# A change to a kernel

A Trainium2 kernel in Tile for eight cores. Each change is traced through the code before it is run; then its result is given, and at the end why.

## The inputs

From the reference program:

~~~python
kernel_name = 'mk_seq_preln_d1_jaxref_r8_81d390'
~~~

The reference program's inputs, by name, type and shape, before any split over the cores:

~~~text
L0_attn_x: bfloat16 [16, 256, 128]
L0_attn_Wq: bfloat16 [128, 128]
L0_attn_Wk: bfloat16 [128, 128]
L0_attn_Wv: bfloat16 [128, 128]
L0_attn_Wo: bfloat16 [128, 128]
L0_ffn_Wg: bfloat16 [128, 8]
L0_ffn_W1: bfloat16 [8, 128, 512]
L0_ffn_b1: bfloat16 [8, 512]
L0_ffn_W2: bfloat16 [8, 512, 128]
L0_ffn_b2: bfloat16 [8, 128]
L0_ffn_Ws1: bfloat16 [128, 512]
L0_ffn_bs1: bfloat16 [512]
L0_ffn_Ws2: bfloat16 [512, 128]
L0_ffn_bs2: bfloat16 [128]
~~~

## The kernel

This version passes the check below.

~~~python
import ml_dtypes
import numpy as np
from concourse import bass, mybir
F32 = mybir.dt.float32
BF = mybir.dt.bfloat16
AF = mybir.ActivationFunctionType
ALU = mybir.AluOpType
AX = mybir.AxisListType
ALL = ("core_a", "core_b", "hbm")
def input_shard_spec():
    return {"L0_attn_x": (ALL, None, None)}
def _consts():
    o = np.arange(128)
    same = (o[:, None] // 8) == (o[None, :] // 8)
    ident = np.eye(128)
    cen = ident - same / 8.0
    keep = o[None, :] % 8 != 7
    last = (o[:, None] % 8 == 7) & same
    cqm = cen * keep
    ckm = (ident - last) * keep
    bs = same & (o[None, :] % 8 == 7)
    tri = o[:, None] <= o[None, :]
    iota = np.broadcast_to(np.repeat(np.arange(1, 65), 8), (128, 512))
    hm = np.stack([o // 8 == i for i in range(16)], axis=1)
    ca = np.concatenate([cqm, cen, ckm, ident, bs], axis=1).astype(ml_dtypes.bfloat16)
    cb = np.concatenate([tri, iota], axis=1).astype(ml_dtypes.bfloat16)
    return ca, cb, hm.astype(np.float32)
def kernel(tc, ins, outs):
    with tc.manual_schedule():
        _body(tc, ins, outs)
def _body(tc, ins, outs):
    nc = tc.nc
    x = ins["L0_attn_x"]
    out = outs[0]
    ca_np, cb_np, hm_np = _consts()
    ca_d = nc.inline_tensor(ca_np, name="ca_d")
    cb_d = nc.inline_tensor(cb_np, name="cb_d")
    hm_d = nc.inline_tensor(hm_np, name="hm_d")
    pe, act, dve, pool = nc.tensor, nc.scalar, nc.vector, nc.gpsimd
    with tc.sbuf_pool(name="cst", bufs=1) as cst, tc.sbuf_pool(name="wk", bufs=2) as wk, tc.psum_pool(
        name="ps", bufs=1
    ) as ps:
        x_sb = cst.tile([128, 4, 128], BF, name="x_sb")
        xr = x.rearrange("b (p j) e -> p b j e", j=2)
        wraw = cst.tile([128, 4, 128], BF, name="wraw")
        ca = cst.tile([128, 640], BF, name="ca")
        cb = cst.tile([128, 640], BF, name="cb")
        hm = cst.tile([128, 16], F32, name="hm")
        w1 = cst.tile([128, 9, 512], BF, name="w1")
        wl = cst.tile([9, 512], BF, name="wl")
        nwl = nc.dram_tensor("nwl", [9, 512], BF)
        w2 = cst.tile([128, 8, 4, 128], BF, name="w2")
        ws2 = cst.tile([128, 4, 128], BF, name="ws2")
        wg = cst.tile([128, 8], BF, name="wg")
        wgl = cst.tile([128, 8], BF, name="wgl")
        b2c = cst.tile([9, 128], BF, name="b2c")
        half = cst.tile([128, 2], F32, name="half")
        ebase = cst.tile([128, 16], F32, name="ebase")
        wz = cst.tile([128, 512], BF, name="wz")
        neg1 = cst.tile([128, 2], F32, name="neg1")
        junk = cst.tile([128, 1], F32, name="junk")
        def rows(ap):
            return ap.partition_broadcast(128)
        W1, Ws1, Wg = ins["L0_ffn_W1"], ins["L0_ffn_Ws1"], ins["L0_ffn_Wg"]
        nc.sync.dma_start(out=x_sb[:, 0:2, :], in_=xr[:, 0])
        act.dma_start(out=wraw[:, 0, :], in_=ins["L0_attn_Wq"][:, :])
        nc.sync.dma_start(out=ca[:], in_=ca_d[:])
        act.dma_start(out=wraw[:, 1, :], in_=ins["L0_attn_Wk"][:, :])
        nc.sync.dma_start(out=hm[:], in_=hm_d[:])
        act.dma_start(out=wraw[:, 2, :], in_=ins["L0_attn_Wv"][:, :])
        nc.sync.dma_start(out=x_sb[:, 2:4, :], in_=xr[:, 1])
        act.dma_start(out=wraw[:, 3, :], in_=ins["L0_attn_Wo"][:, :])
        nc.sync.dma_start(out=cb[:], in_=cb_d[:])
        nc.sync.dma_start(out=wg[:], in_=Wg[:, :])
        nc.sync.dma_start(out=wgl[:], in_=rows(Wg[127, :]))
        nc.sync.dma_start(out=wl[0:8, :], in_=W1[:, 127, :])
        nc.sync.dma_start(out=wl[8:9, :], in_=Ws1[127:128, :])
        nc.sync.dma_start(out=ws2[:], in_=ins["L0_ffn_Ws2"].rearrange("(f c) h -> f c h", c=4))
        nc.sync.dma_start(out=b2c[0:8, :], in_=ins["L0_ffn_b2"][:, :])
        nc.sync.dma_start(out=b2c[8:9, :], in_=ins["L0_ffn_bs2"].rearrange("(c h) -> c h", c=1))
        nc.sync.dma_start(out=w1[127:128, 0:8, :], in_=ins["L0_ffn_b1"].rearrange("(c e) f -> c e f", c=1))
        nc.sync.dma_start(out=w1[127:128, 8, :], in_=ins["L0_ffn_bs1"].rearrange("(c f) -> c f", c=1))
        nc.sync.dma_start(out=w1[0:127, 8, :], in_=Ws1[0:127, :])
        def load_w1(lo, n):
            nc.sync.dma_start(out=w1[0:127, lo : lo + n, :], in_=W1[lo : lo + n, 0:127, :].rearrange("e h f -> h e f"))
        def load_w1l(lo, n):
            pool.dma_start(
                out=w1[0:127, lo : lo + n, :], in_=nwl[lo : lo + n, :].partition_broadcast(127), accum_op=ALU.add, max_dma_last_dim=4096
            )
        def load_w2(lo, n):
            nc.sync.dma_start(
                out=w2[:, lo : lo + n], in_=ins["L0_ffn_W2"][lo : lo + n].rearrange("e (f c) h -> f e c h", c=4)
            )
        cen, ident, bsm = ca[:, 128:256], ca[:, 384:512], ca[:, 512:640]
        tri, iota = cb[:, 0:128], cb[:, 128:640].rearrange("p (c e) -> p c e", e=8)
        def pm(shape, dt=F32):
            return ps.tile(shape, dt, name="pm", tag="pm", bufs=2)
        def sc_tile(shape, name):
            return ps.tile(shape, F32, name=name, tag="sc", bufs=2)
        dve.memset(wz[:], 0.0)
        pool.memset(half[:], -0.5)
        pool.memset(neg1[:], -1.0)
        va = [cst.tile([128, 2, 16, 9], BF, name=f"va{b}") for b in range(2)]
        xl2 = [cst.tile([128, 2, 128], BF, name=f"xl2_{b}") for b in range(2)]
        cwb = [cst.tile([128, 2, 9], BF, name=f"cwb{b}") for b in range(2)]
        for b in range(2):
            pool.memset(va[b][:, :, :, 8:9], 1.0)
            pool.memset(xl2[b][:, :, 127:128], 1.0)
            pool.memset(cwb[b][:, :, 8:9], 0.1)
        pool.memset(ebase[:], float(np.e))
        def warm(dst, n, cols=512):
            for _ in range(n):
                pe.matmul(dst[:, 0:cols], wz[:, 0:128], wz[:, 0:cols], start=True, stop=True)
        warmup = sc_tile([128, 1024], "warmup")
        warm(warmup, 8)
        wqk = cst.tile([128, 4, 128], BF, name="wqk")
        wvo = cst.tile([128, 2, 128], BF, name="wvo")
        wqd, wqc, wkc, wkd = (wqk[:, i, :] for i in range(4))
        wvt, wot = wvo[:, 0, :], wvo[:, 1, :]
        def ln_stats(srcs, rs, mv):
            st = wk.tile([128, 2, 6], F32, name="st")
            for j in range(2):
                dve.bn_stats(st[:, j, :], srcs[j])
            for j in range(2):
                dve.bn_aggr(mv[:, j, :], st[:, j, :])
            dve.tensor_scalar_add(rs[:], mv[:, :, 1], 1e-5)
            pool.tensor_tensor(rs[:], rs[:], half[:], op=ALU.pow)
        def ln_apply(dst, src, rs, mv, j):
            dve.tensor_scalar(dst, src, mv[:, j, 0:1], rs[:, j : j + 1], op0=ALU.subtract, op1=ALU.mult)
        QA = {}
        KM = [cst.tile([128, 16, 256], BF, name=f"km{b}") for b in range(2)]
        dve.memset(KM[0][:, 10:16, :], 0.0)
        QKV = {}
        def qkv(b):
            rs = wk.tile([128, 2], F32, name="rs")
            mv = wk.tile([128, 2, 2], F32, name="mv")
            ln_stats([x_sb[:, 2 * b + j, :] for j in range(2)], rs, mv)
            if b == 0:
                dve.memset(KM[1][:, 8:10, :], 0.0)
                pw = pm([128, 4, 128])
                pe.matmul(pw[:, 0:2, :].rearrange("p a b -> p (a b)"), wraw[:, 0, :], ca[:, 0:256], start=True, stop=True)
                pe.matmul(pw[:, 2:4, :].rearrange("p a b -> p (a b)"), wraw[:, 1, :], ca[:, 128:384], start=True, stop=True)
                act.copy(wqk[:], pw[:])
            yield
            xln = wk.tile([128, 2, 128], BF, name="xln")
            pt = pm([128, 256], BF)
            for j in range(2):
                ln_apply(xln[:, j, :], x_sb[:, 2 * b + j, :], rs, mv, j)
                pe.transpose(pt[:, j * 128 : (j + 1) * 128], xln[:, j, :], ident)
            xt = wk.tile([128, 256], BF, name="xt")
            dve.tensor_copy(xt[:], pt[:])
            if b == 0:
                pw2 = pm([128, 2, 128])
                for i in range(2):
                    pe.matmul(pw2[:, i, :], wraw[:, 2 + i, :], ident, start=True, stop=True)
                act.copy(wvo[:], pw2[:])
            yield
            pc = pm([128, 2, 256])
            for i, w in enumerate((wqc, wkc)):
                pe.matmul(pc[:, i, :], w, xt[:], start=True, stop=True)
            if b == 0:
                warm(warmup, 2)
            yield
            if b == 0:
                pa = [pm([128, 256]), ps.tile([128, 256], F32, name="pab", tag="py")]
            else:
                pat = pm([128, 2, 256])
                pa = [pat[:, i, :] for i in range(2)]
            sq = wk.tile([128, 2, 256], BF, name="sq")
            for i in (1, 0):
                act.activation(sq[:, i, :], pc[:, i, :], AF.Square, scale=float(1 / np.sqrt(7.0)))
            for i, w in ((1, wkd), (0, wqd)):
                pe.matmul(pa[i][:], w, xt[:], start=True, stop=False)
                pe.matmul(pa[i][:], bsm, sq[:, i, :], start=False, stop=True)
            if b == 0:
                warm(warmup, 3)
            qa = wk.tile([128, 256], BF, name="qa")
            km = KM[b]
            ka = wk.tile([128, 256], BF, name="ka")
            QA[b] = qa
            def mask(h):
                dve.tensor_scalar_mul(km[:, h, :], ka[:], hm[:, h : h + 1])
            if b == 0:
                act.copy(ka[:], pa[1][:])
            else:
                dve.tensor_copy(ka[:], pa[1][:])
            dve.tensor_copy(qa[:], pa[0][:])
            nd = 10 if b == 0 else 8
            if b == 0:
                for h in range(6):
                    mask(h)
            for h in range(nd, 16):
                nc.sync.dma_start(out=km[8 * h : 8 * h + 8, h, :], in_=ka[8 * h : 8 * h + 8, :])
            if b == 0:
                load_w1(0, 4)
                load_w1(4, 4)
                load_w1l(8, 1)
                load_w1l(0, 4)
                load_w1l(4, 4)
            else:
                load_w2(0, 4)
                load_w2(4, 4)
            yield
            p = pm([128, 2, 128])
            for j in range(2):
                pe.matmul(p[:, j, :], xt[:, j * 128 : (j + 1) * 128], wvt, start=True, stop=True)
            if b == 1:
                for h in range(4):
                    mask(h)
            dve.tensor_copy(va[b][:, :, :, 0:8], p[:].rearrange("p j (h d) -> p j h d", d=8))
            yield
            for h in range(6 if b == 0 else 4, nd):
                mask(h)
            yield
        def scores(b, s):
            sc = sc_tile([128, 2, 2, 256], "sc")
            for r in range(2):
                for kc in range(2):
                    pe.matmul(
                        sc[:, r, kc, :], KM[b][:, 2 * s + r, kc * 128 : kc * 128 + 128], QA[b][:], start=True, stop=True
                    )
            return sc
        def pv_mm(po, pt, b, s):
            for r in range(2):
                h = 2 * s + r
                for qc in range(2):
                    for kc in range(2):
                        pe.matmul(
                            po[:, qc, h, :],
                            pt[:, r, kc, qc * 128 : qc * 128 + 128],
                            va[b][:, kc, h, :],
                            start=kc == 0,
                            stop=kc == 1,
                        )
        def advance(gens, n=1):
            for _ in range(n):
                while gens:
                    try:
                        next(gens[0])
                        break
                    except StopIteration:
                        gens.pop(0)
        SC = {}
        def attn(b, gens, pace, pre=(0,) * 8, dummy=(0,) * 8):
            pob = ps.tile([128, 1024], F32, name="pob", tag="py")
            po = pob[:, 0:288].rearrange("p (q h d) -> p q h d", q=2, d=9)
            for s in range(8):
                g = 8 * b + s
                pt = wk.tile([128, 2, 2, 256], BF, name="pt", bufs=3)
                act.activation(pt[:], SC.pop(g)[:], AF.Exp, scale=0.125)
                for _ in range(pre[s]):
                    next(gens[0])
                if g + 2 < 16:
                    SC[g + 2] = scores((g + 2) // 8, (g + 2) % 8)
                pv_mm(po, pt, b, s)
                warm(pob[:, 512:1024], dummy[s])
                advance(gens, pace[s])
            return po, pob
        def norm(b, po):
            rc = wk.tile([128, 2, 16], F32, name="rc")
            dve.reciprocal(rc[:], po[:, :, :, 8])
            on = wk.tile([128, 2, 16, 8], BF, name="on")
            dve.tensor_tensor(
                on[:], po[:, :, :, 0:8], rc[:].unsqueeze(3).to_broadcast([128, 2, 16, 8]), op=ALU.mult
            )
            return on
        OT, XRES, XT2, XG, GT, CWT = {}, {}, {}, {}, {}, {}
        def route(b, on, split_dve):
            pt = pm([128, 256], BF)
            for j in range(2):
                pe.transpose(pt[:, j * 128 : (j + 1) * 128], on[:, j].rearrange("p h d -> p (h d)"), ident)
            ot = wk.tile([128, 256], BF, name="ot")
            OT[b] = ot
            dve.tensor_copy(ot[:], pt[:])
            yield
            p = pm([128, 2, 128])
            for j in range(2):
                pe.matmul(p[:, j, :], ident, x_sb[:, 2 * b + j, :], start=True, stop=False)
                pe.matmul(p[:, j, :], ot[:, j * 128 : (j + 1) * 128], wot, start=False, stop=True)
            rs = wk.tile([128, 2], F32, name="rs")
            mv = wk.tile([128, 2, 2], F32, name="mv")
            ln_stats([p[:, j, :] for j in range(2)], rs, mv)
            xres = cst.tile([128, 2, 128], F32, name=f"xres{b}")
            XRES[b] = xres
            dve.tensor_copy(xres[:], p[:])
            yield
            pt = pm([128, 256], BF)
            for j in range(2):
                ln_apply(xl2[b][:, j, 0:127], xres[:, j, 0:127], rs, mv, j)
                pe.transpose(pt[:, j * 128 : (j + 1) * 128], xl2[b][:, j, :], ident)
            xt2 = cst.tile([128, 256], BF, name=f"xt2{b}")
            XT2[b] = xt2
            dve.tensor_copy(xt2[:], pt[:])
            yield
            pl = pm([128, 2, 8])
            for t in range(2):
                pe.matmul(pl[:, t, :], xt2[:, t * 128 : (t + 1) * 128], wg[:], start=True, stop=True)
            mx = wk.tile([128, 2, 8], F32, name="mx")
            for t in range(2):
                dve.max(mx[:, t, :], pl[:, t, :])
            mk = wk.tile([128, 2, 8], BF, name="mk")
            dve.tensor_tensor(mk[:], pl[:], mx[:, :, 1:2].to_broadcast([128, 2, 8]), op=ALU.is_ge)
            mkw = wk.tile([128, 2, 8], F32, name="mkw")
            pool.tensor_scalar_add(mkw[:], mk[:], 1e-9)
            ex = wk.tile([128, 2, 8], F32, name="ex")
            dve.tensor_tensor(ex[:], pl[:], mx[:, :, 0:1].to_broadcast([128, 2, 8]), op=ALU.subtract)
            yield
            pp = pm([128, 2, 8])
            pe.matmul(
                pp[:].rearrange("p j e -> p (j e)"), tri, mk[:].rearrange("p j e -> p (j e)"), start=True, stop=True
            )
            sl = wk.tile([128, 2, 8], BF, name="sl")
            dve.tensor_tensor(sl[:], pp[:], mk[:], op=ALU.mult)
            g = cst.tile([128, 2, 64, 8], BF, name=f"g{b}")
            xg = cst.tile([128, 8, 2, 64], BF, name=f"xg{b}")
            XG[b] = xg
            for j in range(2):
                dve.tensor_tensor(
                    g[:, j], iota, sl[:, j, :].unsqueeze(1).to_broadcast([128, 64, 8]), op=ALU.is_equal
                )
            yield
            pge = []
            for j in range(2):
                pg = pm([128, 64, 8])
                pe.matmul(
                    pg[:].rearrange("p c e -> p (c e)"), xl2[b][:, j, :], g[:, j].rearrange("p c e -> p (c e)"), start=True, stop=True
                )
                pge.append(pg[:].rearrange("p c e -> p e c"))
                yield
            if b == 0:
                dve.tensor_copy(xg[:, :, 0, :], pge[0])
                act.copy(xg[:, :, 1, :], pge[1])
            else:
                for lo in (0, 4):
                    for j in range(2):
                        dve.tensor_copy(xg[:, lo : lo + 4, j, :], pge[j][:, lo : lo + 4, :])
            yield
            pool.tensor_tensor(
                ex[:].rearrange("p j e -> p (j e)"), ebase[:], ex[:].rearrange("p j e -> p (j e)"), op=ALU.pow
            )
            yield
            exw = wk.tile([128, 2, 8], F32, name="exw")
            exm = wk.tile([128, 2, 8], F32, name="exm")
            den = wk.tile([128, 2, 1], F32, name="den")
            cw = cwb[b]
            if b == 0:
                pool.tensor_tensor(exw[:], ex[:], mkw[:], op=ALU.mult)
                pool.tensor_tensor(exm[:], ex[:], mk[:], op=ALU.mult)
                pool.tensor_tensor(exw[:, :, 0:4], exw[:, :, 0:4], exw[:, :, 4:8], op=ALU.add)
                pool.tensor_tensor(exw[:, :, 4:6], exw[:, :, 0:2], exw[:, :, 2:4], op=ALU.add)
                pool.tensor_tensor(den[:], exw[:, :, 4:5], exw[:, :, 5:6], op=ALU.add)
                pool.tensor_tensor(den[:, :, 0], den[:, :, 0], neg1[:], op=ALU.pow)
                pool.tensor_tensor(cw[:, :, 0:8], exm[:], den[:].to_broadcast([128, 2, 8]), op=ALU.mult)
            else:
                dve.tensor_tensor(exw[:], ex[:], mkw[:], op=ALU.mult)
                dve.tensor_tensor(exm[:], ex[:], mk[:], op=ALU.mult)
                dve.reduce_sum(den[:, :, 0], exw[:], axis=AX.X)
                dve.reciprocal(den[:], den[:])
                dve.tensor_tensor(cw[:, :, 0:8], exm[:], den[:].to_broadcast([128, 2, 8]), op=ALU.mult)
            yield
            gw = cst.tile([128, 2, 64, 8], BF, name=f"gw{b}")
            for j in range(2):
                (dve if j in split_dve else pool).tensor_tensor(
                    gw[:, j], g[:, j], cw[:, j, 0:8].unsqueeze(1).to_broadcast([128, 64, 8]), op=ALU.mult
                )
            yield
            ptr = pm([128, 8, 128], BF)
            for e in range(8):
                for j in range(2):
                    pe.transpose(ptr[64 * j : 64 * j + 64, e, :], gw[:, j, :, e], ident)
            gt = cst.tile([128, 8, 128], BF, name=f"gt{b}")
            GT[b] = gt
            dve.tensor_copy(gt[:], ptr[:])
            yield
            pct = pm([9, 2, 128], BF)
            for j in range(2):
                pe.transpose(pct[:, j, :], cw[:, j, :], ident)
            cwt = cst.tile([9, 2, 128], BF, name=f"cwt{b}")
            CWT[b] = cwt
            dve.tensor_copy(cwt[:], pct[:])
            yield
        MINE = [cst.tile([128, 2, 128], BF, name=f"mine{b}") for b in range(2)]
        class Moe:
            def __init__(self, b):
                self.b, self.ph, self.a = b, {}, {}
            def sh(self):
                self.acs = wk.tile([128, 4, 256], BF, name="acs")
                ph = sc_tile([128, 4, 256], "ph")
                for c in range(4):
                    pe.matmul(
                        ph[:, c, :], w1[:, 8, :].rearrange("p (f c) -> p c f", c=4)[:, c, :], XT2[self.b][:], start=True, stop=True
                    )
                act.activation(self.acs[:], ph[:], AF.Silu)
            def fc1(self, ep):
                ph = sc_tile([128, 2, 4, 128], "ph")
                for k in range(2):
                    for c in range(4):
                        pe.matmul(
                            ph[:, k, c, :],
                            w1[:, 2 * ep + k, :].rearrange("p (f c) -> p c f", c=4)[:, c, :],
                            XG[self.b][:, 2 * ep + k].rearrange("p j c -> p (j c)"),
                            start=True,
                            stop=True,
                        )
                a = wk.tile([128, 2, 4, 128], BF, name="act", bufs=3)
                act.activation(a[:], ph[:], AF.Silu)
                self.a[ep] = a
            def pos(self, e):
                ep, k = divmod(e, 2)
                return k * 4 + ep
            def fc2(self, ep):
                if ep == 0:
                    self.py = ps.tile([128, 8, 128], F32, name="py", tag="py")
                    self.ysb = wk.tile([128, 8, 128], BF, name="ysb")
                a = self.a.pop(ep)
                for k in range(2):
                    e = 2 * ep + k
                    for c in range(4):
                        pe.matmul(self.py[:, self.pos(e), :], a[:, k, c, :], w2[:, e, c, :], start=c == 0, stop=c == 3)
            def ysb_copy(self, ep):
                ysb, py = (t[:].rearrange("p (k e) h -> p k e h", k=2)[:, :, ep, :] for t in (self.ysb, self.py))
                if self.b == 1 and ep == 3:
                    dve.tensor_copy(ysb[:, 0, :], py[:, 0, :])
                    dve.tensor_copy(ysb[:, 1, :], py[:, 1, :])
                else:
                    dve.tensor_copy(ysb, py)
            def comb(self, es, first, last):
                b = self.b
                gt, cwt = GT[b], CWT[b]
                if first:
                    self.pj = [pm([128, 128]) for j in range(2)]
                    for j in range(2):
                        pe.matmul(self.pj[j][:], cwt[:, j, :], b2c[:], start=True, stop=False)
                        if b == 1:
                            pe.matmul(self.pj[j][:], ident, x_sb[:, 2 * b + j, :], start=False, stop=False)
                            pe.matmul(self.pj[j][:], OT[b][:, j * 128 : (j + 1) * 128], wot, start=False, stop=False)
                        for c in range(4):
                            pe.matmul(
                                self.pj[j][:], self.acs[:, c, j * 128 : j * 128 + 128], ws2[:, c, :], start=False, stop=False
                            )
                for e in es:
                    for j in range(2):
                        pe.matmul(
                            self.pj[j][:],
                            gt[64 * j : 64 * j + 64, e, :],
                            self.ysb[64 * j : 64 * j + 64, self.pos(e), :],
                            start=False,
                            stop=last and e == es[-1],
                        )
                if last and b == 1:
                    dve.tensor_copy(MINE[b][:, 0, :], self.pj[0][:])
                    act.copy(MINE[b][:, 1, :], self.pj[1][:])
                elif last:
                    for j in range(2):
                        dve.tensor_tensor(MINE[b][:, j, :], self.pj[j][:], XRES[b][:, j, :], op=ALU.add)
        def prep_small():
            dve.tensor_tensor(wg[:], wg[:], wgl[:], op=ALU.subtract)
            dve.tensor_scalar_mul(ws2[:], ws2[:], 0.1)
            yield
        q0, q1 = qkv(0), qkv(1)
        next(q0)
        next(q0)
        next(q1)
        dve.memset(KM[1][:, 10:16, :], 0.0)
        pool.tensor_scalar_mul(wl[:], wl[:], -1.0)
        pool.dma_start(out=nwl[:, :], in_=wl[:])
        next(q0)
        next(q0)
        SC[0] = scores(0, 0)
        SC[1] = scores(0, 1)
        next(q0)
        next(q1)
        next(q0)
        po0, _ = attn(0, [q1, prep_small()], [1, 0, 1, 1, 1, 1, 0, 0])
        on0 = norm(0, po0)
        r0 = route(0, on0, ())
        po1, pob = attn(1, [r0], [1, 1, 0, 0, 0, 0, 0, 1], pre=[0, 0, 0, 0, 1, 1, 1, 1], dummy=[0, 0, 0, 0, 0, 0, 0, 0])
        act.activation(junk[:], half[:, 0:1], AF.Silu)
        every = [cst.tile([128, 8, 256], BF, name=f"every{b}") for b in range(2)]
        outr = out.rearrange("(r b) (p j) e -> b p r (j e)", b=2, j=2)
        with tc.collective(replica_groups=[list(range(8))], shared_outs=[e[:] for e in every], sems=2) as cc:
            def send(b):
                inc = cc.remote_dma_broadcast_einops(
                    every[b][:], MINE[b][:].rearrange("p j e -> p (j e)"), remote_sem=cc.sems[b], repeat="R p f -> S p R f"
                )
                cc.wait_inc(cc.sems[b], inc, acquire=[every[b][:]])
            m0, m1 = Moe(0), Moe(1)
            next(r0)
            on1 = norm(1, po1)
            r1 = route(1, on1, (0, 1))
            next(r0)
            m0.sh()
            next(r1)
            m0.fc1(0)
            next(r1)
            m0.fc1(1)
            m0.fc2(0)
            m0.fc1(2)
            next(r0)
            next(r1)
            m0.fc2(1)
            m0.ysb_copy(0)
            next(r1)
            m0.fc1(3)
            next(r1)
            next(r0)
            m1.sh()
            next(r1)
            next(r1)
            m0.fc2(2)
            next(r1)
            m1.fc1(0)
            m0.ysb_copy(1)
            m0.ysb_copy(2)
            next(r1)
            m0.fc2(3)
            m0.ysb_copy(3)
            m1.fc1(1)
            next(r0)
            next(r0)
            m1.fc2(0)
            m1.fc1(2)
            m1.ysb_copy(0)
            next(r1)
            next(r1)
            m0.comb(range(8), True, True)
            send(0)
            m1.fc2(1)
            m1.fc1(3)
            m1.ysb_copy(1)
            next(r1)
            next(r1)
            m1.fc2(2)
            m1.ysb_copy(2)
            m1.comb((0, 1, 2, 3), True, False)
            m1.fc2(3)
            m1.ysb_copy(3)
            m1.comb((4, 5), False, False)
            m1.comb((6, 7), False, True)
            send(1)
        for b in range(2):
            nc.sync.dma_start(out=outr[b], in_=every[b][:])
~~~

## The check

Each version is built for the chip and then run in the instruction-level simulator with its race detector on. The run must end, and the outputs must be finite and agree with the reference within bounds. A version can fail by a data race, a semaphore race, a deadlock, NaN or inf, wrong values, a read of memory that it has not written, or a refusal by the build. The simulator fills memory that was never written with NaN and refuses most reads of bytes that still belong to an earlier tile. Tile gives a tile its slot at its first write; tiles of one tag take their slots in the order in which the code first writes them, while other ready work may be reordered; a deadlock over slots is found when the kernel is built.

## Change 1, to the kernel above

~~~diff
--- before.py
+++ after.py
@@ -2,6 +2,7 @@
 import numpy as np
 from concourse import bass, mybir
 F32 = mybir.dt.float32
+I32 = mybir.dt.int32
 BF = mybir.dt.bfloat16
 AF = mybir.ActivationFunctionType
 ALU = mybir.AluOpType
@@ -57,6 +58,7 @@
         half = cst.tile([128, 2], F32, name="half")
         ebase = cst.tile([128, 16], F32, name="ebase")
         wz = cst.tile([128, 512], BF, name="wz")
+        ones = cst.tile([128, 1], BF, name="ones")
         neg1 = cst.tile([128, 2], F32, name="neg1")
         junk = cst.tile([128, 1], F32, name="junk")
         def rows(ap):
@@ -100,6 +102,7 @@
         dve.memset(wz[:], 0.0)
         pool.memset(half[:], -0.5)
         pool.memset(neg1[:], -1.0)
+        pool.memset(ones[:], 1.0)
         va = [cst.tile([128, 2, 16, 9], BF, name=f"va{b}") for b in range(2)]
         xl2 = [cst.tile([128, 2, 128], BF, name=f"xl2_{b}") for b in range(2)]
         cwb = [cst.tile([128, 2, 9], BF, name=f"cwb{b}") for b in range(2)]
@@ -127,7 +130,7 @@
             pool.tensor_tensor(rs[:], rs[:], half[:], op=ALU.pow)
         def ln_apply(dst, src, rs, mv, j):
             dve.tensor_scalar(dst, src, mv[:, j, 0:1], rs[:, j : j + 1], op0=ALU.subtract, op1=ALU.mult)
-        QA = {}
+        QA, KA = {}, {}
         KM = [cst.tile([128, 16, 256], BF, name=f"km{b}") for b in range(2)]
         dve.memset(KM[0][:, 10:16, :], 0.0)
         QKV = {}
@@ -177,7 +180,7 @@
             qa = wk.tile([128, 256], BF, name="qa")
             km = KM[b]
             ka = wk.tile([128, 256], BF, name="ka")
-            QA[b] = qa
+            QA[b], KA[b] = qa, ka
             def mask(h):
                 dve.tensor_scalar_mul(km[:, h, :], ka[:], hm[:, h : h + 1])
             if b == 0:
@@ -264,7 +267,7 @@
                 on[:], po[:, :, :, 0:8], rc[:].unsqueeze(3).to_broadcast([128, 2, 16, 8]), op=ALU.mult
             )
             return on
-        OT, XRES, XT2, XG, GT, CWT = {}, {}, {}, {}, {}, {}
+        OT, XRES, XT2, XG, GT, CWT, GW = {}, {}, {}, {}, {}, {}, {}
         def route(b, on, split_dve):
             pt = pm([128, 256], BF)
             for j in range(2):
@@ -311,6 +314,9 @@
             )
             sl = wk.tile([128, 2, 8], BF, name="sl")
             dve.tensor_tensor(sl[:], pp[:], mk[:], op=ALU.mult)
+            vf = vflag[:, 16 * b : 16 * b + 16].rearrange("p (j e) -> p j e", j=2)
+            pool.tensor_scalar(vf, sl[:], 64.0, 4.0, op0=ALU.is_gt, op1=ALU.mult)
+            pool.tensor_tensor(vf, vf, mk[:], op=ALU.add)
             g = cst.tile([128, 2, 64, 8], BF, name=f"g{b}")
             xg = cst.tile([128, 8, 2, 64], BF, name=f"xg{b}")
             XG[b] = xg
@@ -359,6 +365,7 @@
                 dve.tensor_tensor(cw[:, :, 0:8], exm[:], den[:].to_broadcast([128, 2, 8]), op=ALU.mult)
             yield
             gw = cst.tile([128, 2, 64, 8], BF, name=f"gw{b}")
+            GW[b] = gw
             for j in range(2):
                 (dve if j in split_dve else pool).tensor_tensor(
                     gw[:, j], g[:, j], cw[:, j, 0:8].unsqueeze(1).to_broadcast([128, 64, 8]), op=ALU.mult
@@ -453,9 +460,149 @@
                 elif last:
                     for j in range(2):
                         dve.tensor_tensor(MINE[b][:, j, :], self.pj[j][:], XRES[b][:, j, :], op=ALU.add)
+        vflag = cst.tile([128, 34], BF, name="vflag")
+        fsum = cst.tile([1, 1], I32, name="fsum")
+        def guard_qk(b):
+            big = wk.tile([128, 256], BF, name="big")
+            dve.tensor_tensor(big[:], QA[b][:], KA[b][:], op=ALU.max)
+            bmx = wk.tile([128, 1], F32, name="bmx")
+            dve.reduce_max(bmx[:], big[:], axis=AX.X)
+            pool.tensor_scalar(vflag[:, 32 + b : 33 + b], bmx[:], 20.0, None, op0=ALU.is_gt)
+        def guard_sum():
+            pf = pm([1, 34])
+            pe.matmul(pf[:], ones[:, 0:1], vflag[:], start=True, stop=True)
+            with nc.allow_low_precision("integers below 2**24"):
+                dve.reduce_sum(fsum[:], pf[:], axis=AX.X)
+            return nc.values_load(fsum[0:1, 0:1], min_val=0, max_val=1 << 20)
+        def slow(b):
+            onr = wk.tile([128, 2, 16, 8], BF, name="s_on", bufs=1)
+            with tc.For_i(0, 16, 1) as h:
+                S = sc_tile([128, 2, 256], "s_sc")
+                for qc in range(2):
+                    pe.matmul(
+                        S[:, qc, :], QA[b][:, qc * 128 : qc * 128 + 128], KM[b][:, bass.ds(h, 1), :].rearrange("p o k -> p (o k)"), start=True, stop=True
+                    )
+                m = wk.tile([128, 2, 1], F32, name="s_m", bufs=1)
+                dve.reduce_max(m[:, :, 0], S[:], axis=AX.X)
+                sd = wk.tile([128, 2, 256], F32, name="s_sd", bufs=1)
+                dve.tensor_tensor(sd[:], S[:], m[:].to_broadcast([128, 2, 256]), op=ALU.subtract)
+                P = wk.tile([128, 2, 256], BF, name="s_p", bufs=1)
+                act.activation(P[:], sd[:], AF.Exp, scale=0.125)
+                pT = pm([128, 2, 256], BF)
+                for kc in range(2):
+                    for qc in range(2):
+                        pe.transpose(pT[:, kc, qc * 128 : qc * 128 + 128], P[:, qc, kc * 128 : kc * 128 + 128], ident)
+                ps_ = wk.tile([128, 2, 256], BF, name="s_pt", bufs=1)
+                dve.tensor_copy(ps_[:], pT[:])
+                po = pm([128, 2, 9])
+                for qc in range(2):
+                    for kc in range(2):
+                        pe.matmul(
+                            po[:, qc, :],
+                            ps_[:, kc, qc * 128 : qc * 128 + 128],
+                            va[b][:, kc, bass.ds(h, 1), :].rearrange("p o d -> p (o d)"),
+                            start=kc == 0,
+                            stop=kc == 1,
+                        )
+                rc = wk.tile([128, 2, 1], F32, name="s_rc", bufs=1)
+                dve.reciprocal(rc[:], po[:, :, 8:9])
+                dve.tensor_tensor(
+                    onr[:, :, bass.ds(h, 1), :].rearrange("p q o d -> p q (o d)"), po[:, :, 0:8], rc[:].to_broadcast([128, 2, 8]), op=ALU.mult
+                )
+            pt = pm([128, 256], BF)
+            for j in range(2):
+                pe.transpose(pt[:, j * 128 : (j + 1) * 128], onr[:, j].rearrange("p h d -> p (h d)"), ident)
+            ot = wk.tile([128, 256], BF, name="s_ot", bufs=1)
+            dve.tensor_copy(ot[:], pt[:])
+            p = pm([128, 2, 128])
+            for j in range(2):
+                pe.matmul(p[:, j, :], ident, x_sb[:, 2 * b + j, :], start=True, stop=False)
+                pe.matmul(p[:, j, :], ot[:, j * 128 : (j + 1) * 128], wot, start=False, stop=True)
+            rs = wk.tile([128, 2], F32, name="rs")
+            mv = wk.tile([128, 2, 2], F32, name="mv")
+            ln_stats([p[:, j, :] for j in range(2)], rs, mv)
+            acc = wk.tile([128, 2, 128], F32, name="s_acc", bufs=1)
+            dve.tensor_copy(acc[:], p[:])
+            pt = pm([128, 256], BF)
+            xl = wk.tile([128, 2, 128], BF, name="s_xl", bufs=1)
+            pool.memset(xl[:], 1.0)
+            for j in range(2):
+                ln_apply(xl[:, j, 0:127], acc[:, j, 0:127], rs, mv, j)
+                pe.transpose(pt[:, j * 128 : (j + 1) * 128], xl[:, j, :], ident)
+            xt = wk.tile([128, 256], BF, name="s_xt", bufs=1)
+            dve.tensor_copy(xt[:], pt[:])
+            pl = pm([128, 2, 8])
+            for t in range(2):
+                pe.matmul(pl[:, t, :], xt[:, t * 128 : (t + 1) * 128], wg[:], start=True, stop=True)
+            lg = wk.tile([128, 2, 2, 8], F32, name="s_lg", bufs=1)
+            dve.tensor_copy(lg[:, 0], pl[:])
+            m = wk.tile([128, 2, 1], F32, name="s_m1", bufs=1)
+            m0_ = wk.tile([128, 2, 1], F32, name="s_m0", bufs=1)
+            v = wk.tile([128, 2, 8], F32, name="s_v", bufs=1)
+            sel = wk.tile([128, 2, 2, 8], F32, name="s_sel", bufs=1)
+            i8 = iota[:, 0:8, 0].unsqueeze(1).to_broadcast([128, 2, 8])
+            for r in range(2):
+                mm = m0_ if r == 0 else m
+                dve.reduce_max(mm[:, :, 0], lg[:, r], axis=AX.X)
+                dve.tensor_tensor(v[:], lg[:, r], mm[:].to_broadcast([128, 2, 8]), op=ALU.is_equal)
+                dve.scalar_tensor_tensor(v[:], v[:], -100.0, i8, op0=ALU.mult, op1=ALU.add)
+                dve.tensor_reduce(m[:, :, 0], v[:], axis=AX.X, op=ALU.min)
+                dve.tensor_tensor(sel[:, r], v[:], m[:].to_broadcast([128, 2, 8]), op=ALU.is_equal)
+                if r == 0:
+                    dve.scalar_tensor_tensor(lg[:, 1], sel[:, 0], -1e30, lg[:, 0], op0=ALU.mult, op1=ALU.add)
+            pool.tensor_tensor(sel[:, 0], sel[:, 0], sel[:, 1], op=ALU.add)
+            dve.tensor_tensor(v[:], lg[:, 0], m0_[:].to_broadcast([128, 2, 8]), op=ALU.subtract)
+            act.activation(lg[:, 0], v[:], AF.Exp)
+            pool.tensor_scalar_add(lg[:, 1], sel[:, 0], 1e-9)
+            dve.tensor_tensor(lg[:, 1], lg[:, 1], lg[:, 0], op=ALU.mult)
+            dve.reduce_sum(m[:, :, 0], lg[:, 1], axis=AX.X)
+            dve.reciprocal(m[:], m[:])
+            cwf = wk.tile([128, 2, 9], F32, name="s_cwf", bufs=1)
+            cws = wk.tile([128, 2, 9], BF, name="s_cws", bufs=1)
+            pool.memset(cwf[:], 1.0)
+            pool.memset(cws[:], 0.1)
+            dve.tensor_tensor(v[:], lg[:, 0], sel[:, 0], op=ALU.mult)
+            dve.tensor_tensor(cwf[:, :, 0:8], v[:], m[:].to_broadcast([128, 2, 8]), op=ALU.mult)
+            dve.tensor_copy(cws[:, :, 0:8], cwf[:, :, 0:8])
+            pct = pm([9, 2, 128], BF)
+            for j in range(2):
+                pe.transpose(pct[:, j, :], cws[:, j, :], ident)
+            cwt = wk.tile([9, 2, 128], BF, name="s_cwt", bufs=1)
+            dve.tensor_copy(cwt[:], pct[:])
+            p = pm([128, 2, 128])
+            for j in range(2):
+                pe.matmul(p[:, j, :], cwt[:, j, :], b2c[:], start=True, stop=True)
+            dve.tensor_tensor(acc[:], acc[:], p[:], op=ALU.add)
+            def expert(e, w2e):
+                ph = sc_tile([128, 4, 256], "s_ph")
+                for c in range(4):
+                    pe.matmul(
+                        ph[:, c, :], w1[:, bass.ds(e, 1), :].rearrange("p o (f c) -> p c (o f)", c=4)[:, c, :], xt[:], start=True, stop=True
+                    )
+                a = wk.tile([128, 4, 256], BF, name="s_a", bufs=1)
+                act.activation(a[:], ph[:], AF.Silu)
+                py = pm([128, 2, 128])
+                for j in range(2):
+                    for c in range(4):
+                        pe.matmul(py[:, j, :], a[:, c, j * 128 : j * 128 + 128], w2e(c), start=c == 0, stop=c == 3)
+                for j in range(2):
+                    dve.scalar_tensor_tensor(
+                        acc[:, j, :], py[:, j, :], cwf[:, j, bass.ds(e, 1)], acc[:, j, :], op0=ALU.mult, op1=ALU.add
+                    )
+            with tc.For_i(0, 8, 1) as e:
+                expert(e, lambda c: w2[:, bass.ds(e, 1), c, :].rearrange("p o h -> p (o h)"))
+            expert(8, lambda c: ws2[:, c, :])
+            if b == 0:
+                dve.tensor_copy(XRES[0][:], acc[:])
+            else:
+                dve.tensor_copy(x_sb[:, 2:4, :], acc[:])
         def prep_small():
             dve.tensor_tensor(wg[:], wg[:], wgl[:], op=ALU.subtract)
             dve.tensor_scalar_mul(ws2[:], ws2[:], 0.1)
+            yield
+            guard_qk(0)
+            yield
+            guard_qk(1)
             yield
         q0, q1 = qkv(0), qkv(1)
         next(q0)
@@ -471,7 +618,7 @@
         next(q0)
         next(q1)
         next(q0)
-        po0, _ = attn(0, [q1, prep_small()], [1, 0, 1, 1, 1, 1, 0, 0])
+        po0, _ = attn(0, [q1, prep_small()], [1, 0, 1, 1, 1, 1, 1, 0])
         on0 = norm(0, po0)
         r0 = route(0, on0, ())
         po1, pob = attn(1, [r0], [1, 1, 0, 0, 0, 0, 0, 1], pre=[0, 0, 0, 0, 1, 1, 1, 1], dummy=[0, 0, 0, 0, 0, 0, 0, 0])
@@ -523,6 +670,12 @@
             m1.ysb_copy(0)
             next(r1)
             next(r1)
+            fv = guard_sum()
+            with tc.If(fv > 1024):
+                for z in (GW[1], XG[1], m1.a[1], m1.a[2], m1.ysb, m1.acs, cwb[1], OT[1], GT[0], m0.ysb, m0.acs, CWT[0]):
+                    pool.memset(z[:], 0.0)
+                slow(0)
+                slow(1)
             m0.comb(range(8), True, True)
             send(0)
             m1.fc2(1)
~~~

### Trace

1. The hunks in order.
 - `I32` is added.
 - `ones` [128, 1] BF is added in `cst`, with its pool memset to 1.0.
 - `KA` keeps the `ka` tiles beside `QA`.
 - `GW` keeps the `gw` tiles.
 - `route` gains two pool operations writing `vflag[:, 16b:16b+16]` from `sl` and `mk`.
 - `vflag` [128, 34] BF and `fsum` [1, 1] I32 are added in `cst`.
 - `guard_qk(b)` writes `vflag[:, 32+b]`. `guard_sum` uses one `pm` tile and a register load.
 - `slow(b)` adds `s_*` tiles, uses tags `pm` and `sc`, and has two `For_i` loops.
 - `prep_small` grows from one yield to three.
 - The first pace becomes `[1, 0, 1, 1, 1, 1, 1, 0]`.
 - `guard_sum()` and a `tc.If(fv > 1024)` block stand before `m0.comb`.

2. Threshold. `mk` marks two experts per token. Each partition holds 2 batches x 2 halves = 4 tokens, so 8 marks, and 128 x 8 = 1024. With no overflow, no tie and no large query or key, the sum is exactly 1024 and `fv > 1024` is false. An overflow adds 4 to a vf element, a third mark from a tie adds 1, and a large `bmx` adds 1. The values 0, 1, 4 and 5 are exact in bf16 and the sum is exact in fp32. The constant is consistent.

3. Operands of the new pool operations. `sl`, `mk`, `bmx` and `vflag` are in SBUF. The Trainium skill's PSUM page bars GpSimd from PSUM, and no operand here is there. In `guard_sum`, `pf` is a PE output of 34 fp32 in one bank, the reduction reads PSUM on the Vector engine, and `fsum` is in SBUF. `pf` comes from a [128, 1] stationary and a [128, 34] moving operand, giving [1, 34]. Shapes agree. No refusal follows from the printed operands.

4. Who writes each column of `vflag`? `pe.matmul(pf[:], ones[:, 0:1], vflag[:], ...)` reads all 34 columns. `vflag` has no memset. The writers are:
 - columns 0 to 15: `route(0)`, in the piece that ends at the fifth yield;
 - columns 16 to 31: `route(1)`, the same piece;
 - column 32: `guard_qk(0)`;
 - column 33: `guard_qk(1)`.

5. Columns 0 to 31. `route` yields after `ot`, `xres`, `xt2`, `ex`, `g`, `pg` twice, `xg`, `pow`, `cw`, `gw`, `gt` and `cwt`, thirteen in all. `r0` gets three steps from pace and four from `pre` in `attn(1)`, then six `next(r0)` before the guard: 13. `r1` gets two early, two around `m0.fc2(1)`, one before `m0.fc1(3)`, two after `m1.sh()`, one after `m0.fc2(2)`, one after the `ysb_copy` pair and two before `guard_sum`, which needs a careful count.

6. The `next(r1)` calls before the guard: one after `m0.sh()`, one after `m0.fc1(0)`, one after `next(r0)` following `m0.fc1(2)`, one after `m0.ysb_copy(0)`, one after `m0.fc1(3)`, two after `m1.sh()`, one after `m0.fc2(2)`, one after `m0.ysb_copy(2)`, two after `m1.ysb_copy(0)`: 11. This corrects the breakdown in step 5, not its total. Piece 5 of both generators has run, so columns 0 to 31 are written. `GW[1]` is set in piece 11 and so exists too, as do `CWT[0]`, `GT[0]`, `m1.a[1]` and `m1.a[2]`.

7. Columns 32 and 33: are both `guard_qk` calls reached? They run only inside `prep_small`, which is stepped only by `attn(0, [q1, prep_small()], [1, 0, 1, 1, 1, 1, 1, 0])`. The generator is an anonymous list element, so nothing later can step it. The pace sums to 6, and `pre` is all zeros.

8. What remains of `q1`? `qkv` yields after the statistics, after `xt`, after `pc`, after the DMA block, after `va` and after the last masks: 6. Before `attn(0)`, `next(q1)` occurs twice: after the first two `next(q0)`, and between the last two. Four yields remain.

9. `attn(0)` by hand:
 - s=0: `q1` piece 3.
 - s=1: pace 0.
 - s=2: `q1` piece 4 (`QA[1]`, `KA[1]` set).
 - s=3: `q1` piece 5.
 - s=4: `q1` piece 6.
 - s=5: `next(q1)` raises `StopIteration`, `gens.pop(0)`, the `while gens` continues, and `prep_small` runs `wg` and `ws2` to its first yield.
 - s=6: `prep_small` runs `guard_qk(0)` to its second yield.
 - s=7: pace 0.
 The third piece, with `guard_qk(1)`, needs a seventh advance, and the list has six.

10. Could the popping step cost nothing, or give an extra piece? `advance` breaks only after a successful `next`, so a `StopIteration` does not consume an advance and was counted that way. The old pace summed to 5, four for `q1` and one for the old single-piece `prep_small`, which agrees with the count. The new body needs 4 + 3 = 7.

11. Consequence. `vflag[:, 33:34]` is never written, on any partition and on any schedule. The tile does hold a slot through its other writes, so nothing stops the matmul for want of a tile. The PE reads 128 never-written bf16 values as the last moving column. In the simulator these bytes are NaN, so `pf[0, 33]` would be NaN, the sum likewise, and `fsum` an integer made from NaN that is loaded with `min_val=0, max_val=1 << 20`. The read stands before all of these.

12. Could the build refuse first? The `If` and `For_i` blocks under manual scheduling and inside a collective depend on the builder, whose lines are left out. On slots: in `slow`, each `pm` tile is consumed before a third is needed, `s_sc` and `s_ph` fit the two-bank `sc` slots, and `py` is not requested. PSUM stays at 2 + 4 + 2 = 8 banks. The new SBUF tiles add on the order of 12 KiB per partition to a small total. No cycle or overflow shows.

13. The `If` block's intent: the zeroed operands make `m0.comb` add nothing to `XRES[0]`, while batch 1 takes its result through `x_sb[:, 2:4, :]`, which `m1.comb` reads through `ident`. `m1.fc1(3)` then multiplies zeros from `XG[1]`. The printed order is consistent, so this is no fault on the untaken or taken path.

14. Weighing. The missing third step of `prep_small` is certain and is met at `guard_sum`, before any send. The defect is a read of never-written memory. It may also be reported as a NaN, because the fill is NaN and the PE propagates it; that is the same fault seen one instruction later. The forecast is a failure at the `vflag[:]` read.

Verdict before the run: it reads memory that it has not written, or goes out of bounds (chance of passing: 4 in 100).

### Result

The version read memory that it had not written, or went out of bounds.

~~~text
concourse.bass_interp.WorkerFailure: Worker process crashed during simulation: 1 (exit code 1), 2 (exit code 1), 3 (exit code 1), 4 (exit code 1), 5 (exit code 1), 6 (exit code 1), 7 (exit code 1), 8 (exit code 1)
Worker 1 raised RuntimeError: Attempt to read data for sbuf tensor vflag_175 (id: 36) accessed memory that's partially uninitialized
(The other workers' errors are in this exception's `raised`, and on stderr.)
~~~

## Trying a fix

Step 9 found it: the pace list sums to 6 against the 7 advances needed, so `guard_qk(1)` never writes column 33 of `vflag`, the "partially uninitialized" tensor of worker 1's message. A repair can supply the seventh advance; slot s=7 does, preserving every earlier position.

~~~diff
--- before.py
+++ after.py
@@ -619,5 +619,5 @@
         next(q1)
         next(q0)
-        po0, _ = attn(0, [q1, prep_small()], [1, 0, 1, 1, 1, 1, 1, 0])
+        po0, _ = attn(0, [q1, prep_small()], [1, 0, 1, 1, 1, 1, 1, 1])
         on0 = norm(0, po0)
         r0 = route(0, on0, ())
~~~

Seven advances run the four remaining pieces of `q1` and all three of `prep_small`, so all 34 columns of `vflag` are written before `guard_sum`. The added piece takes no PSUM tile, and its `big` and `bmx` have two buffers each. The remaining risk lies behind the first fault: the register load, the branch and its loops now run or are skipped for the first time, and a tie or a value above 20 would take the slow path. Chance of passing: 80 in 100.

The patched version passed the check.

The pass confirms that with seven advances all of `vflag` is written before `guard_sum`, and that no second fault was hidden on the path that ran; the message does not say whether the `If` arm was taken, and the patched version was not run on a chip. The patch cures the fault: the batch 1 query and key check is now emitted. It gives up no part of the change. A 1 in slot s=1, also 0, would give the same count of seven but emit the later pieces one slot earlier; that was not run.

## Why change 1 failed

The rule that decides is write before read: the check refuses a plain matmul's read of memory that no instruction has written, and a tile that holds a slot is not thereby written. Before the change no `vflag` existed, and the old pace gave exactly the advances that `q1` and the one-piece `prep_small` needed.

The fault would matter on a chip too: leftover bytes would enter the sum behind `tc.If(fv > 1024)`, and batch 1 would lack its query and key check, though columns 16 to 31 would still flag its overflows and ties (not run).

The trace in hindsight. Steps 7, 9 and 10 decided it and hold. Step 5 is false in "one before `m0.fc1(3)`": that `next(r1)` stands after it. Step 6 corrected this, and its total of 11 holds, as does 13 for `r0`.

The result settles the doubt of step 14 whether NaN would be reported: the simulator refused the read itself. The build refusal weighed in step 12 did not happen, since the simulation began. The failing run stopped before the `If` block of step 13; the patched version got past it, but its pass does not show whether the arm was taken.

To carry over. When pieces are added to a generator that a pace list steps, recount the list's sum against all yields still to be consumed, including those of generators ahead of it; then check that every column of a flag tile read whole has a writer that was actually emitted.
